# A change to a kernel

A Trainium2 kernel in raw Bass. Each change is traced through the code before it is run; then its result is given, and at the end why.

## The inputs

From the reference program:

~~~python
kernel_name = 'mk_flamingo_gated_d4_seqx_r8_73b3b2'
~~~

The reference program's inputs, by name, type and shape:

~~~text
x: float32 [8, 128, 512]
ctx_4096: float32 [8, 128, 512]
mask_Bx1x4096_ff1: float32 [8, 1, 512]
g_xattn: float32 [4]
g_ffn: float32 [4]
L0_xattn_Wq: float32 [64, 128]
L0_xattn_bq: float32 [64]
L0_xattn_Wk: float32 [64, 128]
L0_xattn_bk: float32 [64]
L0_xattn_Wv: float32 [64, 128]
L0_xattn_bv: float32 [64]
L0_xattn_Wo: float32 [128, 64]
L0_xattn_bo: float32 [128]
L0_ffn_w1: float32 [1376, 512]
L0_ffn_w2: float32 [1376, 512]
L0_ffn_w3: float32 [512, 1376]
L1_ffn_W_org: float32 [512, 512]
L1_ffn_lora_down: float32 [8, 512, 64]
L1_ffn_lora_up: float32 [8, 64, 512]
L1_ffn_lora_keys: float32 [8, 128]
L1_ffn_Wq: float32 [128, 512]
L2_xattn_Wq: float32 [1536, 512]
L2_xattn_Wk: float32 [384, 512]
L2_xattn_Wv: float32 [384, 512]
L2_xattn_Wo: float32 [512, 1536]
L2_ffn_W_base: float32 [512, 512]
L2_ffn_b_base: float32 [512]
L2_ffn_W_router: float32 [8, 512]
L2_ffn_A: float32 [8, 16, 512]
L2_ffn_B: float32 [8, 512, 16]
L3_xattn_wq: float32 [512, 512]
L3_xattn_wk: float32 [128, 512]
L3_xattn_wv: float32 [128, 512]
L3_xattn_wo: float32 [512, 512]
L3_xattn_ln_w: float32 [512]
L3_ffn_w_gate: float32 [1376, 512]
L3_ffn_w_up: float32 [1376, 512]
L3_ffn_w_down: float32 [512, 1376]
~~~

## The kernel

This version passes the check below. Parts that the changes do not touch are left out, as marked.

~~~python
from contextlib import ExitStack
import numpy as np
import concourse.bass as bass
from concourse import mybir
F32 = mybir.dt.float32
F16 = mybir.dt.float16
BF16 = mybir.dt.bfloat16
U32 = mybir.dt.uint32
ALU = mybir.AluOpType
ACT = mybir.ActivationFunctionType
AX = mybir.AxisListType
P = 128
NB = 8
D = 512
KT = D // P
EPS = 1e-5
def after(eng, sem, value):
    eng.wait_ge(sem, value)
    if not isinstance(value, int):
        eng.sem_inc(PASSED[str(eng.engine)], 1)
PASSED = {}
class Chip:
# ... lines 23 to 25 left out
        sb = self.sb
        self.x = sb("x_res", [P, NB, D])
        self.ctx_n = sb("ctx_nat", [P, NB, D])
        self.ctx_t = sb("ctx_tr", [P, KT, NB * P])
# ... lines 30 to 34 left out
        self.tanh_g = sb("tanh_g", [P, 8])
# ... lines 36 to 51 left out
    def sb(self, name, shape, dt=F32, ctx=None):
        return (ctx or self.ctx).enter_context(self.nc.sbuf_tensor(name, shape, dt))
    def sem(self, name, ctx=None):
        if ctx is None:
            return self.ctx.enter_context(self.nc.semaphore(name))
# ... lines 57 to 68 left out
    def x_at(self, b):
        return self.x[:, bass.ds(b, 1), :].rearrange("p a n -> p (a n)")
def row_stats(chip, dve, b, s_x, updates):
    after(dve, s_x, updates)
    chip.nc.vector.bn_stats(chip.ln_stats[:, bass.ds(b, 1), :], chip.x_at(b)).then_inc(chip.ln_sems["stats_ready"], 1)
def layernorm_all(chip, tag, transposed, loads=None, rms=False, prepare=None, scratch=None):
# ... lines 75 to 79 left out
    with ExitStack() as ctx:
        if transposed:
            hn = scratch if scratch is not None else chip.sb("ln_h" + tag, [P, 2, D], F32, ctx)
            ps = ctx.enter_context(nc.psum_tensor("ln_ps" + tag, [P, 2, D], F32))
# ... lines 84 to 170 left out
def load_inputs(chip):
    nc, a = chip.nc, chip.args
    with ExitStack() as ctx:
        ones = chip.sb("ones_f", [P, P], F32, ctx)
        with nc.Block() as block:
            @block.sync
            def _(sp):
# ... lines 178 to 180 left out
                sp.dma_start(chip.ctx_n[:, :, :], a["ctx"].rearrange("b p n -> p b n")).then_inc(chip.s_ctx, 16)
# ... lines 182 to 193 left out
            def _(act):
                act.wait_ge(chip.s_in, 16 * 3)
                nc.scalar.activation(chip.tanh_g[:], chip.gates[:], ACT.Tanh).then_inc(chip.s_tg, 1)
# ... lines 197 to 206 left out
def l0_attention(chip):
    nc, a = chip.nc, chip.args
    h_n = chip.hall[:, :].rearrange("p (b n) -> p b n", b=NB)
    with ExitStack() as ctx:
        sb = lambda n, s, d=F32: chip.sb("a0_" + n, s, d, ctx)
# ... lines 212 to 232 left out
        nmax = sb("neg_max", [P, P])
# ... lines 234 to 239 left out
        tmp = sb("tmp", [P, 2, D])
        s_w = sem("weights_landed")
        s_c = sem("consts_ready")
# ... lines 243 to 264 left out
        s_x = sem("x_updated")
# ... lines 266 to 270 left out
        with ExitStack() as pctx:
            ps = lambda n, s, d=F32: pctx.enter_context(nc.psum_tensor("a0_" + n, s, d))
# ... lines 273 to 277 left out
            with nc.Block() as block:
# ... lines 279 to 302 left out
                def _(pe):
# ... lines 304 to 306 left out
                    pe.sem_inc(s_raw, 2)
                    pe.sem_inc(s_qk, 2)
                    pe.sem_inc(s_or, 1)
                    pe.sem_inc(s_o, 1)
# ... lines 311 to 380 left out
                    def step(b, s, last=False):
                        n = b + 1
                        if not last:
                            proj(n, 0)
                            proj(n, 1)
                        scores_t(b, s, 0)
                        if not last:
                            proj(n, 2)
                        scores_t(b, s, 1)
                        pv(b, s, 0)
                        if not last:
                            proj(n, 3)
                        pv(b, s, 1)
                        scores_t(b, s, 2)
                        if not last:
                            v_proj(n)
                            scores(n, 1 - s, 0)
                        pv(b, s, 2)
                        pv(b, s, 3)
                        scores_t(b, s, 3)
                        if not last:
                            scores(n, 1 - s, 1)
                        pv(b, s, 4)
                        pv(b, s, 5)
                        if not last:
                            scores(n, 1 - s, 2)
                        pv(b, s, 6)
                        if not last:
                            scores(n, 1 - s, 3)
                        pv(b, s, 7)
                        if not last:
                            maxima_as_rows(n)
# ... lines 413 to 419 left out
                def _(act):
                    act.wait_ge(s_w, 16 * 7)
                    act.wait_ge(chip.s_ctx, 16 * (1 + KT))
                    def biased(b, g):
                        after(act, s_proj, b * 4 + (g + 1))
                        after(act, s_qk, b * 4 + (g + 1))
                        nc.scalar.activation(raw[:, g % 2, :], pproj[:, g % 2, :], ACT.Identity,
                                             bias=bqk[:, g:g + 1]).then_inc(s_raw, 1)
# ... lines 428 to 437 left out
                    def step(b, last=False):
                        if not last:
                            biased(b + 1, 0)
                            static_ctx(b + 1)
                            biased(b + 1, 1)
                        for k in range(H0):
                            exponentials(b, k)
                            if k in (1, 3) and not last:
                                biased(b + 1, 2 + k // 2)
                        after(act, s_pv, b * 8 + 8)
                        after(act, s_o, b + 1)
                        nc.scalar.copy(oraw[:, :], po[:, :]).then_inc(s_or, 1)
# ... lines 450 to 457 left out
                def _(dve):
# ... lines 459 to 462 left out
                    nc.vector.tensor_reduce(lo4, gv, AX.X, ALU.add).then_inc(s_c, 1)
# ... lines 464 to 469 left out
                    def second(b):
                        after(dve, s_or, b + 2)
                        nc.vector.reciprocal(rec[:, :], oraw[64:128, :]).then_inc(s_rec, 1)
# ... lines 473 to 475 left out
                    def first(b, s):
# ... lines 477 to 492 left out
                        for m in range(H0 // 2):
# ... lines 494 to 496 left out
                            nc.vector.tensor_reduce(to, psa[:, :, :].rearrange("p e (n j) -> p e n j", n=WN),
                                                    AX.X, ALU.max, negate=True).then_inc(s_max, 1)
# ... lines 499 to 508 left out
            with nc.Block() as block:
# ... lines 510 to 518 left out
                def _(pe):
                    pe.sem_inc(s_y, 2)
# ... lines 521 to 528 left out
                def _(dve):
                    dve.sem_inc(s_x, 2)
                    with dve.Fori(0, NB // 2) as pair:
                        for u in range(2):
# ... lines 533 to 538 left out
                            nc.vector.scalar_tensor_tensor(out=chip.x_at(b), in0=tmp[:, u, :],
                                                           scalar=chip.tanh_g[:, 0:1], in1=chip.x_at(b),
                                                           op0=ALU.mult, op1=ALU.add).then_inc(s_x, 1)
# ... lines 542 to 562 left out
def l0_ffn(chip):
# ... lines 564 to 576 left out
    with ExitStack() as ctx:
        sb = lambda n, s, d=F32: chip.sb("f0_" + n, s, d, ctx)
        sem = lambda n: chip.sem("f0_" + n, ctx)
        ps = lambda n, s, d=F32: ctx.enter_context(nc.psum_tensor("f0_" + n, s, d))
# ... lines 581 to 594 left out
        s_n = sem("normalized")
# ... lines 596 to 608 left out
        s_x = sem("x_updated")
# ... lines 610 to 627 left out
        with nc.Block() as block:
            @block.sync
            def _(sp):
                with sp.Fori(1, MT // 2) as i:
                    for u in range(2):
                        m = i * 2 + u
                        after(sp, s_sg, m * LEVELS - LEVELS)
                        sp.dma_start(wch[:, u, 0:D], w1[bass.ds(m * P, P), :]).then_inc(s_wl[u], 16)
                        sp.dma_start(wch[:, u, D:2 * D], w2[bass.ds(m * P, P), :]).then_inc(s_wl[u], 16)
                        sp.dma_start(wch[:, u, 2 * D:C], w3[:, bass.ds(m * D, D)]).then_inc(s_wl[u], 16)
# ... lines 638 to 643 left out
            def _(pe):
                pe.sem_inc(s_used, RING)
                pe.sem_inc(s_u, 2)
# ... lines 647 to 674 left out
                def step(m, u):
                    for k in range(LEVELS):
                        level(m + 1, k)
                        if k % 3 == 2:
                            gemm(m, u, k // 3)
                    for idx in (5, 6, 7):
                        gemm(m, u, idx)
                    transposed(m + 1, 0)
                    for idx in (8, 9, 10):
                        gemm(m, u, idx)
                    transposed(m + 1, 1)
                    for idx in range(11, 16):
                        gemm(m, u, idx)
# ... lines 688 to 702 left out
                step(0, 0)
                with pe.Fori(0, (MT - 3) // 2) as i:
                    for u in range(2):
                        step(i * 2 + (u + 1), 1 - u)
                step(MT - 2, 1)
# ... lines 708 to 712 left out
                for i in range(NB):
                    if i in (0, NB // 2):
                        pe.wait_ge(s_h, 2 * MT + 1 + i // (NB // 2))
                    if i >= 2:
                        pe.wait_ge(s_x, i - 1)
# ... lines 718 to 723 left out
            def _(act):
                act.sem_inc(s_sil, 2)
# ... lines 726 to 730 left out
                def w3_scaled(m, u):
                    after(act, s_used, m * LEVELS + (LEVELS + RING))
                    after(act, s_ams, m + 1)
                    for g in range((LAST3 if isinstance(m, int) and m == MT - 1 else D) // 64):
                        to = q3[:, bass.ds(m * D + 64 * g, 64)] if not isinstance(m, int) else \
# ... lines 736 to 746 left out
                def step(m, u):
                    silu(m, 0)
                    w3_scaled(m + 1, 1 - u)
                    stored(m + 1, 1 - u, 0)
                    stored(m + 1, 1 - u, 1)
                    silu(m, 1)
# ... lines 753 to 760 left out
                step(0, 0)
                with act.Fori(0, (MT - 3) // 2) as i:
                    for u in range(2):
                        step(i * 2 + (u + 1), 1 - u)
                step(MT - 2, 1)
# ... lines 766 to 771 left out
            def _(dve):
                dve.sem_inc(s_h, 2)
                def maxima(m, u, landed):
                    after(dve, s_wl[u], landed)
                    nc.vector.tensor_reduce(am[:, u, :], blocks(wch[:, u, :]), AX.X, ALU.max,
                                            apply_absolute_value=True).then_inc(s_am, 1)
                def normalized(m, u, first=False):
                    after(dve, s_am, m * 2 + 1)
                    nc.vector.tensor_scalar(rec[:, u, :], am[:, u, :], 1e-37, None, ALU.max).then_inc(s_am, 1)
                    after(dve, s_am, m * 2 + 2)
                    nc.vector.reciprocal(rec[:, u, :], rec[:, u, :]).then_inc(s_rec, 1)
                    if not first:
                        after(dve, s_q3, m - 1)
                    nc.vector.tensor_scalar(ams[:, u, :], am[:, u, :], CODE_UNIT, None, ALU.mult).then_inc(s_ams, 1)
                    after(dve, s_rec, m + 1)
                    nc.vector.tensor_tensor(blocks(wch[:, u, :]), blocks(wch[:, u, :]), per_block(rec[:, u, :], NBLK),
                                            ALU.mult).then_inc(s_n, 1)
# ... lines 789 to 802 left out
                def product(m, g):
# ... lines 804 to 806 left out
                    out = hid[0:r, m, g * D:(g + 1) * D] if isinstance(m, int) else \
                        hid[0:r, bass.ds(m, 1), g * D:(g + 1) * D].rearrange("p a n -> p (a n)")
                    nc.vector.tensor_tensor(out, pu[0:r, g, :], sil[0:r, g, :], ALU.mult).then_inc(s_h, 1)
                def step(m, u, landed, more=True):
                    sides(m + 1, 1 - u, range(0, 5))
                    if not (isinstance(m, int) and m == 0):
                        product(m - 1, 1)
                    sides(m + 1, 1 - u, range(5, LEVELS))
                    if more:
                        maxima(m + 2, u, landed)
                    scaled(m + 1, 1 - u)
                    if more:
                        normalized(m + 2, u)
                    product(m, 0)
                maxima(0, 0, 48)
                normalized(0, 0, first=True)
                sides(0, 0, range(LEVELS))
                maxima(1, 1, 48)
                scaled(0, 0, first=True)
                normalized(1, 1, first=True)
                step(0, 0, 96)
                with dve.Fori(0, (MT - 3) // 2) as i:
                    for u in range(2):
                        step(i * 2 + (u + 1), 1 - u, i * 48 + (96 + 48 * u))
                step(MT - 2, 1, None, more=False)
# ... lines 832 to 834 left out
                for b in range(NB):
                    dve.wait_ge(s_d, b + 1)
                    nc.vector.scalar_tensor_tensor(out=chip.x_at(b), in0=psum[:, b % 2, :], scalar=chip.tanh_g[:, 4:5],
                                                   in1=chip.x_at(b), op0=ALU.mult, op1=ALU.add).then_inc(s_x, 1)
                    row_stats(chip, dve, b, s_x, b + 1)
# ... lines 840 to 850 left out
def l2_attention_weights(chip):
    r = chip.regA
    q, kv = HEADS2 * HD2, KV2 * HD2
    o1 = KT * q
    o2, o3 = o1 + KT * kv, o1 + 2 * KT * kv
# ... lines 856 to 860 left out
    wq, wk, wv, wo = l2_attention_weights(chip)
    a, landed, loads = chip.args, chip.s_l2a, []
    for k in range(KT):
        raw_k = a["l2_wk"][:, k, :].rearrange("p (r u d) -> p u r d", r=KV2, d=32)
        raw_q = a["l2_wq"][:, k, :].rearrange("p (r g u d) -> p u g r d", r=KV2, d=32, u=U2)
        for u in range(U2):
            loads.append((wk[:, k, u * P:(u + 1) * P].rearrange("p (r d) -> p r d", d=32), raw_k[:, u], landed))
            for g in range(HEADS2 // KV2):
                at = (u * (HEADS2 // KV2) + g) * P
                loads.append((wq[:, k, at:at + P].rearrange("p (r d) -> p r d", d=32), raw_q[:, u, g], landed))
    return loads + [(wv, a["l2_wv"], landed), (wo, a["l2_wo"], landed)]
U2 = HD2 // 32
L2_LOADS = KT * U2 * (1 + HEADS2 // KV2) + 2
H1, C1 = 8, 16
def l1_attention(chip):
    nc = chip.nc
    layernorm_all(chip, "a1", transposed=False, loads=l1_ffn_loads(chip))
    h_n = chip.hall[:, :].rearrange("p (b n) -> p b n", b=NB)
    KW = P + H1
    with ExitStack() as ctx:
# ... lines 881 to 889 stand in the diff
        eq = sb("exp_q", [P, 2, D])
        kt = sb("k_t", [P, 2, KT, P])
        kv = sb("kv", [P, 2, KW])
        drec = sb("den_rec", [P, 2, KT, H1])
        tmp = sb("tmp", [P, 2, D])
        s_c = sem("const_ready")
        s_k = sem("head_columns_ready")
        s_nmx = sem("neg_max_ready")
        s_ek = sem("exp_k_ready")
        s_eq = sem("exp_q_ready")
        s_tr = sem("k_transposed")
        s_kt = sem("k_t_ready")
        s_krec = sem("k_rec_ready")
        s_kvp = sem("kv_product_ready")
        s_kv = sem("kv_ready")
        s_out = sem("out_ready")
        s_dr = sem("den_rec_ready")
        s_t = sem("tmp_ready")
        s_y = sem("y_ready")
        s_x = sem("x_updated")
        with nc.Block() as block:
            @block.sync
            def _(sp):
                for dst, src, landed in l2_attention_loads(chip):
                    sp.dma_start(dst, src).then_inc(landed, 16)
            @block.gpsimd
            def _(pool):
                nc.gpsimd.memset(same[:], 1.0).then_inc(s_c, 1)
                v = same[:, :].rearrange("p (g e) -> p g e", g=H1)
                pool.wait_ge(s_c, 1)
                nc.gpsimd.affine_select(out=v, in_=v, compare_op=ALU.is_ge, fill=0.0, base=0,
                                        pattern=[[-C1, H1], [0, C1]], channel_multiplier=1).then_inc(s_c, 1)
                pool.wait_ge(s_c, 2)
                nc.gpsimd.affine_select(out=v, in_=v, compare_op=ALU.is_ge, fill=0.0, base=C1 - 1,
                                        pattern=[[C1, H1], [0, C1]], channel_multiplier=-1).then_inc(s_c, 1)
            @block.scalar
            def _(act):
                with act.Fori(0, NB // 2) as pair:
# ... lines 928 to 958 stand in the diff
                        after(pe, s_kv, b + 1)
                        for k in range(KT):
# ... lines 961 to 1001 stand in the diff
                        nc.vector.reciprocal(drec[:, u, :, :], pout[:, u, :, P:KW]).then_inc(s_dr, 1)
                        after(dve, s_dr, b + 1)
                        nc.vector.tensor_tensor(tmp[:, u, :].rearrange("p (k g e) -> p k g e", k=KT, g=H1),
# ... lines 1005 to 1020 stand in the diff
    layernorm_all(chip, "f1", transposed=True)
    h_t = chip.hall[:, :].rearrange("p (k t) -> p k t", k=KT)
    worg, down, up, wq, keys = l1_ffn_weights(chip)
    with ExitStack() as ctx:
        sb = lambda n, s, d=F32: chip.sb("f1_" + n, s, d, ctx)
        sem = lambda n: chip.sem("f1_" + n, ctx)
        ps = lambda n, s, d=F32: ctx.enter_context(nc.psum_tensor("f1_" + n, s, d))
        psc, phl, pout = ps("ps_score", [P, 2, D]), ps("ps_hl", [P, 2, D]), ps("ps_out", [P, 2, D])
        ones = sb("ones", [P, P])
        hs = sb("h_b", [P, 2, KT, P])
        hm = sb("h_sum", [P, 2, KT])
        qb = sb("q_bcast", [P, 2, P])
        nmx = sb("neg_max", [P, 2, 1])
        e8 = sb("exp", [P, 2, E1])
        es = sb("exp_sum", [P, 2, 1])
        er = sb("exp_rec", [P, 2, 1])
        cc = sb("coeff", [P, 2, KT])
        hl = sb("hl", [P, 2, KT, P])
        s_c = sem("const_ready")
# ... lines 1040 to 1051 left out
        s_x = sem("x_updated")
        with nc.Block() as block:
            @block.gpsimd
            def _(pool):
                nc.gpsimd.memset(ones[:], 1.0).then_inc(s_c, 1)
                with pool.Fori(0, NB // 2) as pair:
                    for u in range(2):
                        b = pair * 2 + u
                        after(pool, s_y, b + 1)
                        nc.gpsimd.tensor_copy(hs[:, u, :, :], h_t[:, :, bass.ds(b * P, P)]).then_inc(s_hs, 1)
            @block.tensor
            def _(pe):
                pe.wait_ge(chip.s_l1f, 16 * 5)
                pe.sem_inc(s_y, 2)
                with pe.Fori(0, NB // 2) as pair:
# ... lines 1067 to 1083 left out
                    for u in range(2):
                        b = pair * 2 + u
                        after(pe, s_x, b + 1)
                        for k in range(KT):
                            nc.tensor.matmul(pout[:, u, :], hs[:, u, k, :], worg[:, k, :], start=(k == 0), stop=False)
                        after(pe, s_hl, b + 1)
                        for t in range(KT):
                            mm = nc.tensor.matmul(pout[:, u, :], hl[:, u, t, :], up[:, t, :], start=False,
# ... lines 1092 to 1094 left out
            def _(act):
                with act.Fori(0, NB // 2) as pair:
                    for u in range(2):
                        b = pair * 2 + u
                        after(act, s_nmx, b + 1)
                        nc.scalar.activation(e8[:, u, :], psc[:, u, 0:E1], ACT.Exp, bias=nmx[:, u, :],
                                             accum_out=es[:, u, :]).then_inc(s_e, 1)
            @block.vector
            def _(dve):
                dve.sem_inc(s_x, 2)
                dve.wait_ge(s_c, 1)
                with dve.Fori(0, NB // 2) as pair:
                    for u in range(2):
                        b = pair * 2 + u
                        after(dve, s_hs, b + 1)
                        nc.vector.tensor_reduce(hm[:, u, :], hs[:, u, :, :], AX.X, ALU.add).then_inc(s_hm, 1)
# ... lines 1111 to 1116 left out
                    for u in range(2):
                        b = pair * 2 + u
                        after(dve, s_sc, b + 1)
                        nc.vector.tensor_reduce(nmx[:, u, :], psc[:, u, 0:E1], AX.X, ALU.max, negate=True)\
                          .then_inc(s_nmx, 1)
                    for u in range(2):
                        b = pair * 2 + u
                        after(dve, s_e, b + 1)
                        nc.vector.reciprocal(er[:, u, :], es[:, u, :]).then_inc(s_er, 1)
# ... lines 1126 to 1135 left out
                    for u in range(2):
                        b = pair * 2 + u
                        after(dve, s_y, b + 3)
                        nc.vector.scalar_tensor_tensor(out=chip.x_at(b), in0=pout[:, u, :], scalar=chip.tanh_g[:, 5:6],
                                                       in1=chip.x_at(b), op0=ALU.mult, op1=ALU.add).then_inc(s_x, 1)
                        row_stats(chip, dve, b, s_x, b + 3)
def l2_attention(chip):
# ... lines 1143 to 1148 left out
    U = HD2 // 32
    with ExitStack() as ctx:
        sb = lambda n, s, d=F32: chip.sb("a2_" + n, s, d, ctx)
# ... lines 1152 to 1157 left out
        kt = sb("k_t", [P, U, 2 * P])
# ... lines 1159 to 1161 left out
        nmax = sb("neg_max", [P, P])
# ... lines 1163 to 1168 left out
        s_c = sem("const_ready")
# ... lines 1170 to 1190 left out
        s_x = sem("x_updated")
# ... lines 1192 to 1197 left out
        ps = lambda n, s, d=F32: ctx.enter_context(nc.psum_tensor("a2_ps_" + n, s, d))
        pst, pb, po, py = ps("st", [P, KV2, D]), ps("b", [P, 2, D]), ps("o", [P, D]), ps("y", [P, D])
# ... lines 1200 to 1202 left out
        with nc.Block() as block:
            @block.tensor
            def _(pe):
                pe.wait_ge(chip.s_l2a, 16 * L2_LOADS)
                pe.wait_ge(s_c, 3)
                def queries(b, u, free=None):
                    if free:
                        after(pe, *free)
                    for g in range(G2):
                        for k in range(KT):
                            mm = nc.tensor.matmul(pb[:, u % 2, g * P:(g + 1) * P], wq_of(k, u, g),
                                                  h_t[:, k, bass.ds(b * P, P)], start=(k == 0), stop=(k == KT - 1))
                    mm.then_inc(s_qp, 1)
                def keys(b, u, free=None):
                    if free:
                        after(pe, *free)
                    for part, src in ((0, chip.ctx_t), (1, h_t)):
                        for k in range(KT):
                            mm = nc.tensor.matmul(pb[:, 1 - u % 2, part * P:(part + 1) * P], wk_of(k, u),
                                                  src[:, k, bass.ds(b * P, P)], start=(k == 0), stop=(k == KT - 1))
                    mm.then_inc(s_kp, 1)
                def values(b, part, free=None):
# ... lines 1225 to 1227 left out
                    for k in range(KT):
                        mm = nc.tensor.matmul(py[:, 0:KV2 * HD2], (cs, hs)[part][:, k, :], wv[:, k, :],
# ... lines 1230 to 1343 left out
            def _(act):
                def static_copies(b):
                    nc.scalar.copy(cs[:], chip.ctx_t[:, :, bass.ds(b * P, P)]).then_inc(s_cs, 1)
                    nc.scalar.copy(hs[:], h_t[:, :, bass.ds(b * P, P)]).then_inc(s_cs, 1)
# ... lines 1348 to 1350 left out
                def keys(b, u):
                    after(act, s_kp, b * 3 + (u + 1))
                    nc.scalar.copy(kt[:, u, :], pb[:, 1 - u % 2, 0:2 * P]).then_inc(s_kt, 1)
# ... lines 1354 to 1392 left out
            def _(dve):
# ... lines 1394 to 1397 left out
                def updated(b):
                    after(dve, s_y, b + 1)
                    nc.vector.scalar_tensor_tensor(out=chip.x_at(b), in0=py[:, :], scalar=chip.tanh_g[:, 2:3],
                                                   in1=chip.x_at(b), op0=ALU.mult, op1=ALU.add).then_inc(s_x, 1)
                    row_stats(chip, dve, b, s_x, b + 1)
# ... lines 1403 to 1405 left out
                def keys16(b, u):
                    after(dve, s_kt, b * 3 + (u + 1))
                    nc.vector.tensor_copy(k16[:, u, :], kt[:, u, :]).then_inc(s_16, 1)
                def values(b, part):
                    after(dve, s_vp, b * 2 + (part + 1))
                    nc.vector.tensor_copy(v[:, part, :, 0:HD2],
                                          py[:, 0:KV2 * HD2].rearrange("p (g e) -> p g e", g=KV2)).then_inc(s_v, 1)
                def maxima(b, pair):
                    after(dve, s_sa, b * 2 + (pair + 1))
                    for half in range(2):
                        to = nmax[:, :].rearrange("p (r x) -> p r x", r=KV2)[:, 2 * half:2 * half + 2,
                                                                             2 * pair:2 * pair + 2]
                        nc.vector.tensor_reduce(to, pst[:, 2 * half:2 * half + 2, :]
                                                .rearrange("p r (e s) -> p r e s", e=2), AX.X, ALU.max, negate=True)\
                          .then_inc(s_max, 1)
# ... lines 1421 to 1426 left out
                def normalized(b, r):
                    after(dve, s_pv, b * 4 + (r + 1))
                    og = po[:, 0:G2 * (HD2 + 1)].rearrange("p (g e) -> p g e", g=G2)
                    nc.vector.reciprocal(rec[:, r % 2, :], og[:, :, HD2]).then_inc(s_rec, 1)
                    after(dve, s_rec, b * 4 + (r + 1))
                    nc.vector.tensor_tensor(o[:, r * G2 * HD2:(r + 1) * G2 * HD2].rearrange("p (g e) -> p g e", g=G2),
                                            og[:, :, 0:HD2], rec[:, r % 2, :].rearrange("p (g a) -> p g a", a=1)
                                            .broadcast_to([P, G2, HD2]), ALU.mult).then_inc(s_o, 1)
# ... lines 1435 to 1473 left out
def l2_ffn(chip):
# ... lines 1475 to 1477 left out
    wra, wbase, wb, bias = l2_ffn_weights(chip)
    with ExitStack() as ctx:
        sb = lambda n, s, d=F32: chip.sb("f2_" + n, s, d, ctx)
        sem = lambda n: chip.sem("f2_" + n, ctx)
        ps = lambda n, s, d=F32: ctx.enter_context(nc.psum_tensor("f2_ps_" + n, s, d))
        pr, ptr, pout = ps("ra", [P, 2, D]), ps("tr", [P, 2, D]), ps("out", [P, 2, D])
# ... lines 1484 to 1488 left out
        nmx = sb("neg_max", [P, 2, 1])
# ... lines 1490 to 1499 left out
        s_c = sem("const_ready")
# ... lines 1501 to 1506 left out
        s_tr = sem("weighted_transposed")
        s_hwt = sem("weighted_t_ready")
        s_y = sem("y_ready")
        s_x = sem("x_updated")
        with nc.Block() as block:
            @block.gpsimd
            def _(pool):
# ... lines 1514 to 1516 left out
                with pool.Fori(0, NB // 2) as pair:
                    for u in range(2):
                        b = pair * 2 + u
                        after(pool, s_y, b + 1)
                        nc.gpsimd.tensor_copy(hs[:, u, :, :], h_t[:, :, bass.ds(b * P, P)]).then_inc(s_hs, 1)
                l3_queries_laid_out(chip, pool)
            @block.tensor
            def _(pe):
                pe.wait_ge(chip.s_l2f, 16 * 4)
                pe.wait_ge(s_c, 3)
                pe.sem_inc(s_y, 2)
                with pe.Fori(0, NB // 2) as pair:
# ... lines 1529 to 1535 left out
                    for u in range(2):
# ... lines 1537 to 1542 left out
                        nc.tensor.transpose(ptr[:, u, 0:P], hw[:, u, :], chip.ident[:]).then_inc(s_tr, 1)
                        after(pe, s_hwt, b + 1)
                        nc.tensor.matmul(pout[:, u, :], hwt[:, u, :], wb, start=False, stop=True).then_inc(s_y, 1)
            @block.scalar
            def _(act):
                with act.Fori(0, NB // 2) as pair:
                    for u in range(2):
                        b = pair * 2 + u
                        after(act, s_nmx, b + 1)
                        nc.scalar.activation(e8[:, u, :], pr[:, u, 0:E2], ACT.Exp, bias=nmx[:, u, :]).then_inc(s_e, 1)
                    for u in range(2):
                        b = pair * 2 + u
                        after(act, s_tr, b + 1)
                        nc.scalar.copy(hwt[:, u, :], ptr[:, u, 0:P]).then_inc(s_hwt, 1)
            @block.vector
            def _(dve):
                dve.sem_inc(s_x, 2)
# ... lines 1560 to 1563 left out
                with dve.Fori(0, NB // 2) as pair:
# ... lines 1565 to 1569 left out
                    for u in range(2):
# ... lines 1571 to 1578 left out
                        nc.vector.reciprocal(tr[:, u, :], ts[:, u, :]).then_inc(s_ch, 1)
# ... lines 1580 to 1594 left out
                    for u in range(2):
                        b = pair * 2 + u
                        after(dve, s_y, b + 3)
                        nc.vector.scalar_tensor_tensor(out=chip.x_at(b), in0=pout[:, u, :], scalar=chip.tanh_g[:, 6:7],
                                                       in1=chip.x_at(b), op0=ALU.mult, op1=ALU.add).then_inc(s_x, 1)
# ... lines 1600 to 1701 left out
def l3_attention(chip):
# ... lines 1703 to 1710 left out
    with ExitStack() as ctx:
        sb = lambda n, s, d=F32: chip.sb("a3_" + n, s, d, ctx)
# ... lines 1713 to 1724 left out
        nmax = sb("neg_max", [P, P])
# ... lines 1726 to 1741 left out
        s_tr = sem("weights_transposed")
        s_ws = sem("weights_stored")
        s_wm = sem("w_down_middle_stored")
        s_c = sem("const_ready")
        s_k = sem("masks_ready")
# ... lines 1747 to 1764 left out
        s_x = sem("x_updated")
# ... lines 1766 to 1773 left out
        ps = lambda n, s, d=F32: ctx.enter_context(nc.psum_tensor("a3_ps_" + n, s, d))
        pa, pst = ps("a", [P, 2, D]), ps("st", [P, 2, D])
        po, pden = ps("o", [P, D]), ps("den", [P, D])
        pm, py = ps("mix", [P, D]), ps("y", [P, D])
        pk, pv_, pn = pm[:, 0:2 * P], pm[:, 2 * P:3 * P], pm[:, 3 * P:4 * P]
        with nc.Block() as block:
            @block.sync
            def _(sp):
                gu, down = chip.args["l3_wgu"], chip.args["l3_wd"]
                with sp.Fori(0, NB) as j:
                    for p, (at, r) in enumerate(GU):
                        after(sp, s_q, j * 4 + (p + 1))
                        sp.dma_start(raw[p][0:r, :], gu[bass.ds(j * STEP_ROWS + at, r), :]).then_inc(s_wl[p], 16)
                    after(sp, s_q, j * 4 + 4)
                    for half in range(2):
                        sp.dma_start(raw[3][WDR * half:WDR * half + WDR, :],
                                     down[bass.ds(j * WDR, WDR), WDO * half:WDO * half + WDC]).then_inc(s_wl[3], 16)
            @block.tensor
            def _(pe):
                pe.wait_ge(s_c, 5)
                pe.sem_inc(s_tr, 4)
                pe.wait_ge(s_k, 5)
                pe.sem_inc(s_pv, 1)
                pe.sem_inc(s_kv, 1)
# ... lines 1798 to 1869 left out
                def weights_transposed(j, f):
# ... lines 1871 to 1889 left out
                    mm.then_inc(s_tr, 1)
                def step(b, s, before=True, last=False):
                    n = b + 1
                    scores_t(b, s, 0)
                    if not last:
                        queries(n, range(0, 4))
                    scores_t(b, s, 1)
                    if not last:
                        queries(n, range(4, 8))
                    scores_t(b, s, 2)
                    if not last:
                        keys_and_values(n)
                    scores_t(b, s, 3)
                    if before:
                        weights_transposed(b - 1, 0)
                    scores_t(b, s, 4)
                    if before:
                        weights_transposed(b - 1, 1)
                    if not last:
                        scores(n, 1 - s, 0)
                    scores_t(b, s, 5)
                    if before:
                        weights_transposed(b - 1, 2)
                    if not last:
                        scores(n, 1 - s, 1)
                    scores_t(b, s, 6)
                    if before:
                        weights_transposed(b - 1, 3)
                    scores_t(b, s, 7)
                    if not last:
                        scores(n, 1 - s, 2)
                    if before:
                        output(b - 1)
                    weighted_values(b, s, 0)
                    weighted_values(b, s, 1)
                    if not last:
                        scores(n, 1 - s, 3)
                        maxima_as_rows(n)
# ... lines 1928 to 1938 left out
                pe.wait_ge(s_x, NB + 1)
# ... lines 1940 to 1942 left out
            def _(act):
                def context(b):
                    after(act, s_kv, b + 1)
                    nc.scalar.copy(cs[:], chip.ctx_t[:, :, bass.ds(b * P, P)]).then_inc(s_cs, 1)
# ... lines 1947 to 1975 left out
                def step(b, s, before=True, last=False):
                    if not last:
                        context(b + 1)
                    exponentials(b, 0)
                    exponentials(b, 1)
                    if not last:
                        queries(b + 1, 1 - s)
                    exponentials(b, 2)
                    if not last:
                        keys(b + 1)
                    exponentials(b, 3)
                    if before:
                        weights_stored(b - 1, 0)
                    exponentials(b, 4)
                    if before:
                        weights_stored(b - 1, 1)
                    exponentials(b, 5)
                    if before:
                        weights_stored(b - 1, 2)
                    exponentials(b, 6)
                    if before:
                        weights_stored(b - 1, 3)
                    exponentials(b, 7)
# ... lines 1999 to 2010 left out
            def _(dve):
                dve.sem_inc(s_o, 1)
                dve.sem_inc(s_k4, 1)
                dve.sem_inc(s_x, 1)
                id_ = chip.ident[:, :]
                nc.vector.tensor_reduce(head4[:], id_.rearrange("p (b i) -> p i b", i=QG), AX.X, ALU.add)\
                  .then_inc(s_k, 1)
                for c in range(NC):
                    nc.vector.tensor_reduce(sel2c[:, c:c + 1],
                                            id_.rearrange("p (r c i) -> p c r i", r=RG, c=8)[:, c], AX.XY, ALU.add)\
                      .then_inc(s_k, 1)
                nc.vector.tensor_reduce(lowk[:, 0:1], id_.rearrange("p (r h y) -> p h r y", r=RG, h=2)[:, 1], AX.XY,
                                        ALU.add, negate=True).then_inc(s_k, 1)
                dve.wait_ge(s_k, 4)
                nc.vector.tensor_copy(sel2[:, :, :], sel2c[:, :].rearrange("p (c a) -> p c a", a=1)
                                      .broadcast_to([P, NC, P])).then_inc(s_k, 1)
                def updated(b):
                    after(dve, s_y, b + 1)
                    nc.vector.scalar_tensor_tensor(out=chip.x_at(b), in0=py[:, :], scalar=chip.tanh_g[:, 3:4],
                                                   in1=chip.x_at(b), op0=ALU.mult, op1=ALU.add).then_inc(s_x, 1)
                    row_stats(chip, dve, b, s_x, b + 2)
# ... lines 2032 to 2054 left out
                def maxima(b, unit):
                    c, pair = unit // 2, unit % 2
                    after(dve, s_sa, b * 4 + (unit + 1))
                    to = nmax[:, :].rearrange("p (r x) -> p r x", r=RG)[:, 2 * pair:2 * pair + 2, QG * c:QG * c + QG]
                    nc.vector.tensor_reduce(to, pa[:, :, :].rearrange("p e (i j) -> p e i j", i=QG), AX.X, ALU.max,
                                            negate=True).then_inc(s_max, 1)
# ... lines 2061 to 2071 left out
                def step(b, s, before=True):
                    j, n = b, b + 1
                    rounding(j, 0, 0)
                    rounding(j, 0, 1)
                    rounding(j, 0, 2)
                    front(n, 1 - s)
                    rounding(j, 0, 3)
                    rounding(j, 1, 0)
                    maxima(n, 0)
                    rounding(j, 1, 1)
                    rounding(j, 1, 2)
                    maxima(n, 1)
                    rounding(j, 1, 3)
                    rounding(j, 2, 0)
                    maxima(n, 2)
                    rounding(j, 2, 1)
                    rounding(j, 2, 2)
                    if before:
                        updated(b - 1)
                    maxima(n, 3)
                    rounding(j, 2, 3)
                    maxima_spread(n)
                    back(b)
                    for part in range(4):
                        rounding(j, 3, part)
# ... lines 2097 to 2113 left out
def l3_ffn(chip):
# ... lines 2115 to 2119 left out
    with ExitStack() as ctx:
        sb = lambda n, s, d=F32: chip.sb("f3_" + n, s, d, ctx)
        sem = lambda n: chip.sem("f3_" + n, ctx)
        ps = lambda n, s, d=F32: ctx.enter_context(nc.psum_tensor("f3_ps_" + n, s, d))
# ... lines 2124 to 2132 left out
        ptr = ps("tr", [P, 2, 2 * D], BF16)
# ... lines 2134 to 2145 left out
        s_x = sem("x_updated")
        with nc.Block() as block:
# ... lines 2148 to 2234 left out
            def _(dve):
# ... lines 2236 to 2247 left out
                def updated(b):
                    after(dve, s_y, b + 1)
                    nc.vector.scalar_tensor_tensor(out=chip.x_at(b), in0=pd[:, :], scalar=chip.tanh_g[:, 7:8],
                                                   in1=chip.x_at(b), op0=ALU.mult, op1=ALU.add).then_inc(s_x, 1)
# ... lines 2252 to 2285 left out
        chip = Chip(nc, ctx, args, out)
# ... lines 2287 to 2340 left out
~~~

## The check

Each version is built for the chip and then run in the instruction-level simulator with its race detector on. The run must end, and the outputs must be finite and agree with the reference within bounds. A version can fail by a data race, a semaphore race, a deadlock, NaN or inf, wrong values, a read of memory that it has not written, or a refusal by the build. The simulator fills memory that was never written with NaN and refuses most reads of bytes that still belong to an earlier tile. The race detector takes semaphore waits and drains, with what follows from them, as order. Queue order serves between TensorE's matmuls and transposes, except in the row-tile case below; on another engine it does not order a compute instruction's write after an earlier compute instruction's read, whatever the distance. It also counts as data races, when nothing orders them, two engines on one PSUM bank and 32-partition quadrant, reads included; two matmuls from different row tiles of one tiling mode into one bank and quadrant; and two Pool instructions in which different Q7 cores both read or both write the same 16 partitions, the cores being counted from each operand's start partition. A wait on an engine's compute instruction covers its earlier compute instructions. Most reads of SBUF or PSUM bytes last written under another tensor's name are refused, padding included.

## Change 1, to the kernel above

~~~diff
--- before.py
+++ after.py
@@ -881,9 +881,10 @@
         sb = lambda n, s, d=F32: chip.sb("a1_" + n, s, d, ctx)
         sem = lambda n: chip.sem("a1_" + n, ctx)
         ps = lambda n, s, d=F32: ctx.enter_context(nc.psum_tensor("a1_" + n, s, d))
-        ptr, pkv, pout = ps("ps_tr", [P, 2, D]), ps("ps_kv", [P, 2, D]), ps("ps_out", [P, 2, KT, D // 2])
+        ptr, pout = ps("ps_tr", [P, 2, D]), ps("ps_out", [P, 2, KT, D // 2])
+        pkv, py = ps("ps_kv", [P, 4, P]), ps("ps_y", [P, D])
         same = sb("same_head", [P, P])
-        nmx = sb("neg_max", [P, 2, 1])
+        nmx = sb("neg_max", [P, NB])
         ek = sb("exp_k", [P, 2, D])
         ksum = sb("k_sum", [P, 2, 1])
         krec = sb("k_rec", [P, 2, 1])
@@ -928,31 +929,36 @@
                     for u in range(2):
                         b = pair * 2 + u
                         after(act, s_nmx, b + 1)
+                        after(act, s_tr, b + 1)
+                        nc.scalar.activation(ek[:, u, :], chip.ctx_n[:, bass.ds(b, 1), :].rearrange("p a n -> p (a n)"),
+                                             ACT.Exp, bias=nmx[:, bass.ds(b, 1)], accum_out=ksum[:, u, :])\
+                          .then_inc(s_ek, 1)
+                    for u in range(2):
+                        b = pair * 2 + u
                         after(act, s_out, b + 1)
-                        nc.scalar.activation(ek[:, u, :], chip.ctx_n[:, bass.ds(b, 1), :].rearrange("p a n -> p (a n)"),
-                                             ACT.Exp, bias=nmx[:, u, :], accum_out=ksum[:, u, :]).then_inc(s_ek, 1)
                         nc.scalar.activation(eq[:, u, :], h_n[:, bass.ds(b, 1), :].rearrange("p a n -> p (a n)"),
                                              ACT.Exp).then_inc(s_eq, 1)
             @block.tensor
             def _(pe):
                 pe.wait_ge(s_c, 3)
+                pe.sem_inc(s_tr, 2)
                 pe.sem_inc(s_out, 2)
-                with pe.Fori(0, NB // 2) as pair:
-                    for u in range(2):
-                        b = pair * 2 + u
-                        after(pe, s_ek, b + 1)
-                        after(pe, s_x, b + 1)
+                def keys_transposed(pair):
+                    for u in range(2):
+                        after(pe, s_ek, pair * 2 + (u + 1))
                         for k in range(KT):
                             mm = nc.tensor.transpose(ptr[:, u, k * P:(k + 1) * P], ek[:, u, k * P:(k + 1) * P],
                                                      chip.ident[:])
                         mm.then_inc(s_tr, 1)
+                def key_values(pair):
                     for u in range(2):
                         b = pair * 2 + u
                         after(pe, s_kt, b + 1)
                         for k in range(KT):
-                            mm = nc.tensor.matmul(pkv[:, u, 0:P], kt[:, u, k, :], chip.ctx_t[:, k, bass.ds(b * P, P)],
+                            mm = nc.tensor.matmul(pkv[:, u, :], kt[:, u, k, :], chip.ctx_t[:, k, bass.ds(b * P, P)],
                                                   start=(k == 0), stop=(k == KT - 1))
                         mm.then_inc(s_kvp, 1)
+                def outputs(pair):
                     for u in range(2):
                         b = pair * 2 + u
                         after(pe, s_eq, b + 1)
@@ -961,41 +967,47 @@
                             mm = nc.tensor.matmul(pout[:, u, k, 0:KW], eq[:, u, k * P:(k + 1) * P], kv[:, u, :],
                                                   start=True, stop=True)
                         mm.then_inc(s_out, 1)
+                def transposed_back(pair):
                     for u in range(2):
                         b = pair * 2 + u
                         after(pe, s_t, b + 1)
+                        after(pe, s_x, b + 1)
                         for k in range(KT):
-                            mm = nc.tensor.transpose(ptr[:, u, k * P:(k + 1) * P], tmp[:, u, k * P:(k + 1) * P],
+                            mm = nc.tensor.transpose(py[:, k * P:(k + 1) * P], tmp[:, u, k * P:(k + 1) * P],
                                                      chip.ident[:])
                         mm.then_inc(s_y, 1)
+                keys_transposed(0)
+                with pe.Fori(0, NB // 2 - 1) as pair:
+                    key_values(pair)
+                    keys_transposed(pair + 1)
+                    outputs(pair)
+                    transposed_back(pair)
+                key_values(NB // 2 - 1)
+                outputs(NB // 2 - 1)
+                transposed_back(NB // 2 - 1)
             @block.vector
             def _(dve):
-                dve.sem_inc(s_x, 2)
-                dve.wait_ge(s_c, 3)
-                for u in range(2):
-                    nc.vector.tensor_copy(kv[:, u, P:KW], same[:, :].rearrange("p (g e) -> p g e", g=H1)[:, :, 0])\
-                      .then_inc(s_k, 1)
-                dve.wait_ge(s_k, 2)
+                dve.sem_inc(s_x, 1)
                 def maxima(pair):
                     for u in range(2):
-                        nc.vector.tensor_reduce(nmx[:, u, :], chip.ctx_n[:, bass.ds(pair * 2 + u, 1), :], AX.X, ALU.max,
+                        b = pair * 2 + u
+                        nc.vector.tensor_reduce(nmx[:, bass.ds(b, 1)], chip.ctx_n[:, bass.ds(b, 1), :], AX.X, ALU.max,
                                                 negate=True).then_inc(s_nmx, 1)
-                def attend(pair, more=True):
-                    for u in range(2):
-                        b = pair * 2 + u
-                        after(dve, s_tr, b + 1)
+                def keys_stored(pair):
+                    for u in range(2):
+                        after(dve, s_tr, pair * 2 + (u + 3))
                         nc.vector.tensor_copy(kt[:, u, :, :], ptr[:, u, :].rearrange("p (k c) -> p k c", k=KT))\
                           .then_inc(s_kt, 1)
+                def key_values(pair):
                     for u in range(2):
                         b = pair * 2 + u
                         after(dve, s_ek, b + 1)
                         nc.vector.reciprocal(krec[:, u, :], ksum[:, u, :]).then_inc(s_krec, 1)
                         after(dve, s_krec, b + 1)
                         after(dve, s_kvp, b + 1)
-                        nc.vector.scalar_tensor_tensor(out=kv[:, u, 0:P], in0=pkv[:, u, 0:P], scalar=krec[:, u, :],
+                        nc.vector.scalar_tensor_tensor(out=kv[:, u, 0:P], in0=pkv[:, u, :], scalar=krec[:, u, :],
                                                        in1=same[:, :], op0=ALU.mult, op1=ALU.mult).then_inc(s_kv, 1)
-                    if more:
-                        maxima(pair + 1)
+                def normalized(pair):
                     for u in range(2):
                         b = pair * 2 + u
                         after(dve, s_out, b + 3)
@@ -1005,16 +1017,33 @@
                                                 pout[:, u, :, 0:P].rearrange("p k (g e) -> p k g e", g=H1),
                                                 drec[:, u, :, :].rearrange("p k (g a) -> p k g a", a=1)
                                                 .broadcast_to([P, KT, H1, C1]), ALU.mult).then_inc(s_t, 1)
+                def updated(pair):
                     for u in range(2):
                         b = pair * 2 + u
                         after(dve, s_y, b + 1)
-                        nc.vector.scalar_tensor_tensor(out=chip.x_at(b), in0=ptr[:, u, :], scalar=chip.tanh_g[:, 1:2],
+                        nc.vector.scalar_tensor_tensor(out=chip.x_at(b), in0=py[:, :], scalar=chip.tanh_g[:, 1:2],
                                                        in1=chip.x_at(b), op0=ALU.mult, op1=ALU.add).then_inc(s_x, 1)
-                        row_stats(chip, dve, b, s_x, b + 3)
+                        row_stats(chip, dve, b, s_x, b + 2)
+                def step(pair, further, more=True):
+                    key_values(pair)
+                    if further:
+                        maxima(pair + 2)
+                    if more:
+                        keys_stored(pair + 1)
+                    normalized(pair)
+                    updated(pair)
                 maxima(0)
-                with dve.Fori(0, NB // 2 - 1) as pair:
-                    attend(pair)
-                attend(NB // 2 - 1, more=False)
+                maxima(1)
+                dve.wait_ge(s_c, 3)
+                for u in range(2):
+                    nc.vector.tensor_copy(kv[:, u, P:KW], same[:, :].rearrange("p (g e) -> p g e", g=H1)[:, :, 0])\
+                      .then_inc(s_k, 1)
+                dve.wait_ge(s_k, 2)
+                keys_stored(0)
+                with dve.Fori(0, NB // 2 - 2) as pair:
+                    step(pair, further=True)
+                step(NB // 2 - 2, further=False)
+                step(NB // 2 - 1, further=False, more=False)
 E1, R1 = 8, 64
 def l1_ffn(chip):
     nc = chip.nc
~~~

### Trace

1. The diff hunk by hunk.
- PSUM: `pkv` goes from `[P, 2, D]` to `[P, 4, P]`, `py` `[P, D]` is new, `ptr` and `pout` keep their shapes. `nmx` becomes `[P, NB]`.
- ScalarE: the `ek` exponentials of a pair come first, gated on `s_nmx` and the new `s_tr` wait. The `s_out` wait now gates only `eq`.
- TensorE: `pe.sem_inc(s_tr, 2)` is added. The body splits into `keys_transposed`, `key_values`, `outputs` and `transposed_back`, with the keys of the next pair transposed early. The back transpose goes to `py` and waits on `s_x`.
- VectorE: the `s_x` credit drops from 2 to 1. `maxima` runs two pairs ahead, `keys_stored` one pair ahead, `updated` reads `py`, and `row_stats` waits `b + 2`.

2. PSUM space. Per partition, `ptr` is 2·512·4 = 4096 bytes (2 banks) and `pout` is 2·4·256·4 = 8192 bytes (4 banks). `pkv` is 4·128·4 = 2048 bytes (1 bank) and `py` is 2048 bytes (1 bank). That totals 8 banks, 16 KiB, which fits exactly. Every matmul output stays inside one bank.

3. Do the two halves of `pkv` still sit in separate banks? Formerly `pkv[:, u, 0:P]` had a stride of 512 fp32, one bank per `u`. Now `pkv[:, 0, :]` is bytes 0 to 511 and `pkv[:, 1, :]` is bytes 512 to 1023, so both lie in one bank on all four quadrants.

4. Pair 0 through that bank. VectorE runs `keys_stored(0)` for both u, bringing `s_kt` to 1 and then 2, before it reaches `key_values(0)`. TensorE passes `after(pe, s_kt, 1)`, writes `pkv[:, 0, :]` and raises `s_kvp` to 1. It then passes `after(pe, s_kt, 2)` and writes `pkv[:, 1, :]` with four matmuls.
VectorE, for u = 0, waits for `s_ek` at 1, `s_krec` at 1 and `s_kvp` at 1, then reads `in0=pkv[:, u, :]`. Does anything place that read after the u = 1 matmuls, or before them? The read needs only the first `s_kvp` increment. The u = 1 matmuls need only `s_kt` at 2, which VectorE gave before the read. Neither waits on the other.
The Trainium skill's PSUM page says that a TensorE write and a VectorE read in one bank and quadrant collide even at disjoint columns, and that the hardware does not arbitrate. This is a bank conflict under the check's rule, and it recurs in every pair.

5. Accumulation in the shared bank. The `start=True` of u = 1 clears the bits of u = 0, but that group is complete by then and no later matmul accumulates on it. Data values survive, so this part is harmless.

6. The moved `ek` exponentials and `ksum`. ScalarE for b = 2 writes `accum_out=ksum[:, 0, :]`. VectorE reads the b = 0 value with `nc.vector.reciprocal(krec[:, u, :], ksum[:, u, :])` inside `key_values(0)`. What holds ScalarE back?
- `after(act, s_nmx, 3)` is met by `maxima(1)`, issued before `keys_stored(0)`.
- `after(act, s_tr, 3)`, with a credit of 2, is met by the first transpose of pair 0.
- The preceding `eq` exponentials for b = 0 and 1 need `s_out` at 1 and 2, which the credit supplies.

None of these follows the reciprocal. Previously `after(act, s_out, b + 1)` stood before `ek`. For b = 2 it asked for 3, hence `outputs` of b = 0, which waits on `s_kv`, hence the reciprocal. That wait now follows `ek` in the queue. So the write of `ksum[:, 0, :]` and its earlier read are unordered: a second data race, and a possible wrong denominator.

7. The same for a middle trip. At b = 4, `s_nmx` at 5 comes from `maxima(2)`, which follows `key_values(0)`, and `s_tr` at 5 comes from `keys_transposed(1)`. The preceding `eq` for b = 3 needs `s_out` at 4, that is `outputs(0)`. The reader of `ksum` for b = 2 is in `key_values(1)`, after all of these. The race stands there too. The buffer `ek` itself is safe: `s_tr` at b + 1 means that TensorE has read the value of two blocks earlier.

8. `ptr` reuse. `keys_transposed(1)` overwrites `ptr[:, 0, :]`. TensorE has passed `key_values(0)`, which waited for `s_kt` at 1 and 2, so `keys_stored(0)` has finished reading both halves. Within a pair, the u halves of `ptr` are separate banks.

9. `py` is one bank shared by both u. `transposed_back` for b = 1 waits `s_x` at 2: the credit of 1 plus the update of b = 0. VectorE's read is therefore done before the next write. In the other direction `after(dve, s_y, b + 1)` covers all four transposes. `row_stats` with `b + 2` matches the credit of 1. This closes.

10. Liveness. `maxima` covers pairs 0 and 1 up front, then 2 and 3 from the two loop trips. `keys_stored` covers 0 up front, then 1 and 2 in the loop, and 3 in `step(NB // 2 - 2, further=False)`. TensorE's `keys_transposed(1)` needs `s_ek` at 3 and 4; ScalarE issues those before `eq` of pair 1, whose `s_out` at 3 comes from `outputs(0)`, later in TensorE's queue. In the last pair, `outputs(3)` needs `s_eq` at 8, reached from `s_out` at 6 after `outputs(2)`. No cycle appears.

11. Other reuse. `kv` is rewritten in `key_values(1)` after `normalized(0)` waited for `s_out` at 3 and 4. `tmp` is rewritten after `updated(0)` waited for `s_y`. `pout` is rewritten after TensorE waited for `s_t`. `nmx` has one column per block, so running ahead overwrites nothing. All have a writer before their first read.

12. Forecast. Two data races are found. The `pkv` bank conflict in pair 0 has no ordering on any schedule, and the `ksum` overwrite at b = 2 is likewise unordered. Both fall in the data race class, and no build or liveness fault precedes them. The race detector is expected to stop the version, most likely at `pkv` or at `ksum` in `l1_attention`.

Verdict before the run: it fails with a data race (chance of passing: 3 in 100).

### Result

The version failed with a data race.

~~~text
RaceCondition: Single-core race (core 0)
READ(a1_k_sum) without proper synchronization with prior op WRITE(a1_k_sum) which is Activation instruction #275, but this READ is only synchronized with Activation instructions through #272.
Prior Instruction I-3719 : ACT Activation out=[dt.float32@a1_exp_k_set:[[1024, 128], [1, 512]], dt.float32@a1_k_sum_set:[[2, 128], [1, 1]]] in=[dt.float32@ctx_nat_set:R[Activation_tmp_3713][[4096, 128], [1, 512]], dt.float32@a1_neg_max_set:R[Activation_tmp_3717][[8, 128], [1, 1]], 1, 0] func=ActivationFunctionType.Exp  update:S[a1_exp_k_ready]++1
Current Instruction I-3949 : DVE Reciprocal out=[dt.float32@a1_k_rec_set:[[2, 128], [1, 1]]] in=[dt.float32@a1_k_sum_set:[[2, 128], [1, 1]]]  update:S[a1_k_rec_ready]++1
~~~

## Trying a fix

Step 6 found it: Activation #275, writing `a1_k_sum`, is unordered with DVE Reciprocal I-3949, synchronized only through #272. ScalarE needs a wait on the reciprocal two blocks back, through `s_krec`. Step 4's shared `pkv` bank also needs TensorE to wait for `s_kv` between halves.

~~~diff
--- before.py
+++ after.py
@@ -931,4 +931,5 @@
                         after(act, s_nmx, b + 1)
                         after(act, s_tr, b + 1)
+                        after(act, s_krec, b + 1)
                         nc.scalar.activation(ek[:, u, :], chip.ctx_n[:, bass.ds(b, 1), :].rearrange("p a n -> p (a n)"),
                                              ACT.Exp, bias=nmx[:, bass.ds(b, 1)], accum_out=ksum[:, u, :])\
@@ -955,4 +956,6 @@
                         b = pair * 2 + u
                         after(pe, s_kt, b + 1)
+                        if u:
+                            after(pe, s_kv, b)
                         for k in range(KT):
                             mm = nc.tensor.matmul(pkv[:, u, :], kt[:, u, k, :], chip.ctx_t[:, k, bass.ds(b * P, P)],
@@ -989,4 +992,5 @@
             def _(dve):
                 dve.sem_inc(s_x, 1)
+                dve.sem_inc(s_krec, 2)
                 def maxima(pair):
                     for u in range(2):
@@ -1004,5 +1008,5 @@
                         after(dve, s_ek, b + 1)
                         nc.vector.reciprocal(krec[:, u, :], ksum[:, u, :]).then_inc(s_krec, 1)
-                        after(dve, s_krec, b + 1)
+                        after(dve, s_krec, b + 3)
                         after(dve, s_kvp, b + 1)
                         nc.vector.scalar_tensor_tensor(out=kv[:, u, 0:P], in0=pkv[:, u, :], scalar=krec[:, u, :],
~~~

With a credit of 2, `s_krec` at b + 1 puts each `ksum` write after the reciprocal two blocks earlier, and VectorE's own wait moves to b + 3. `s_kv` at b keeps the second `pkv` group behind the first read; `outputs` already orders the next pair. The new waits close no cycle, since each needs only work queued earlier. No memory is added. What remains is a fault that the first one hid, which seems unlikely. Chance of passing: 87 in 100.

The patched version passed the check.

The run confirms that the two waits together satisfy the detector; the patched version was not run on a chip. It cures the fault with two `ksum` slots kept, and gives up some run-ahead: `ek` waits for the reciprocal two blocks back, and the second `pkv` group for the first read. "also needs TensorE to wait" is too strong: making VectorE's first read wait for both `s_kvp` increments would also serve. The `s_kv` hunk was not tested alone.

## Why change 1 failed

The deciding rule comes from the check: only waits and drains, with what follows from them, order two engines. Before the change, `after(act, s_out, b + 1)` stood before `ek` and led back through `outputs` and `s_kv` to the reciprocal. The Trainium skill says that engines run independently and synchronize only through semaphores, so a chip could divide by block 2's sum.

The trace in hindsight. Step 6 decided it: same buffer, same missing wait, and the former protection traced correctly.

Step 10 is false in "reached from `s_out` at 6": the `eq` of block 7 waits for 8, the credit of 2 plus six increments from the first three `outputs`. Liveness is unaffected.

The failing run settles `ksum`. It does not settle the `pkv` bank conflict of step 4, which it did not report. The printed lines support that step. The patched version removes the conflict together with the `ksum` race, so its pass does not show that the detector would have reported it.

To carry over. When a producer is moved ahead of a wait to run earlier, list every buffer it writes, small accumulator outputs included, and find for each reused slot the wait that follows its last reader. When PSUM slots are packed into one bank, check that waits keep any two engines' accesses to the same 32-partition quadrant of that bank apart, in either order and reads against reads included.
